# Two transformer layers with windowed and causal attention and routed feed-forward

A Trainium2 kernel in raw Bass, and a series of changes to it. Each change is traced through the code, then its result is given.

The kernel runs two layers, each with modulated normalization, attention over 32 units (2 batches of 16 heads) and a routed feed-forward part, as one hand-synchronized stream per engine. The Tensor engine writes projections, scores, values, gates and feed-forward products into the eight banks of `PS`; the Scalar and Vector engines copy, exponentiate and reduce them, the Pool engine forms the low parts of split operands, and SP loads weights and the per-unit `qk` slots. Attention goes over the scores twice: `maxima_pass` finds each row's maximum, and `values_pass` recomputes the scores keys-major and multiplies the Scalar engine's exponentials of them by the values, four units to a group. Every reuse of a bank or buffer across engines is ordered by counting semaphores such as `st`, `p`, `mod_ps`, `gate_taken` and `v_taken`.

## The inputs

The reference program's inputs, by name, type and shape:

~~~text
L0_attn_x: float32 [2, 512, 256]
L0_attn_w_qkv: float32 [768, 256]
L0_attn_w_out: float32 [256, 256]
L0_ffn_Wg: float32 [16, 256]
L0_ffn_W1: float32 [16, 176, 256]
L0_ffn_W3: float32 [16, 176, 256]
L0_ffn_W2: float32 [16, 256, 176]
L0_ffn_Ws1: float32 [352, 256]
L0_ffn_Ws3: float32 [352, 256]
L0_ffn_Ws2: float32 [256, 352]
L0_c: float32 [2, 256]
L0_wmod: float32 [256, 1536]
L1_attn_Wq: float32 [256, 256]
L1_attn_bq: float32 [256]
L1_attn_Wk: float32 [16, 256]
L1_attn_bk: float32 [16]
L1_attn_Wv: float32 [16, 256]
L1_attn_bv: float32 [16]
L1_attn_Wo: float32 [256, 256]
L1_attn_bo: float32 [256]
L1_ffn_w12: float32 [8, 256, 256]
L1_ffn_w3: float32 [8, 256, 128]
L1_ffn_router_w: float32 [8, 256]
L1_ffn_expert_bias: float32 [8]
L1_ffn_sw1: float32 [1024, 256]
L1_ffn_sw2: float32 [1024, 256]
L1_ffn_sw3: float32 [256, 1024]
L1_c: float32 [2, 256]
L1_wmod: float32 [256, 1536]
~~~

## The kernel

This version passes the check below. Parts that the changes do not touch are left out, as marked.

~~~python
from contextlib import ExitStack
import numpy as np
import concourse.bass as bass
from concourse import mybir
F32 = mybir.dt.float32
F32R = mybir.dt.float32r
I32 = mybir.dt.int32
ACT = mybir.ActivationFunctionType
ALU = mybir.AluOpType
X = mybir.AxisListType.X
P = 128
B, S, D = 2, 512, 256
KC = D // P
NT = S // P
H, DH = 16, 16
UNITS = B * H
WIN = 64
KEYS0 = P + WIN
NEG = -2.0 ** 100
EPS = 1e-5
SCALE = DH ** -0.5
VW = 2 * DH
OC = H * VW // P
ROWS = 4 * DH
ROWSM = ROWS + 2
MAX_BANK = [4, 6]
Y_BANK = [0, 2]
LOGIT_BANK = 5
GATE_BANK = [6, 5]
SLOTS = 4
QUADS = UNITS // SLOTS
BQ = QUADS // B
# ... lines 33 to 37 left out
O_BANK = [6, 7]
SPAN0 = NT * KEYS0
EXPERTS = [16, 8]
INTER = [176, 128]
SHARED = [352, 1024]
SHT = [-(-n // P) for n in SHARED]
TILES = [SHT[l] + EXPERTS[l] * INTER[l] // P for l in range(2)]
GR = 16
EG = P // GR
HALVES = [n // EG for n in EXPERTS]
TW = 2 * D + D
SELK = 32
EARLY = 2
EU = 2 * EARLY
CONSTS = 35
RSQRT_MAGIC = float(0x5F3759DF)
def build(nc, io, out):
    ctx = ExitStack()
    with ctx:
        def sb(name, shape, dt=F32):
            return ctx.enter_context(nc.sbuf_tensor(name, shape, dt))
        def sem(name):
            return ctx.enter_context(nc.semaphore(name))
        PS = ctx.enter_context(nc.psum_tensor("PS", [P, 8, 512], F32))
        q_scr = [nc.dram_tensor(f"q{l}_scr", [UNITS, ROWSM, S], F32, kind="Internal").ap() for l in range(2)]
        k0_scr = nc.dram_tensor("k0_scr", [UNITS, 2, DH, S], F32, kind="Internal").ap()
        k1_scr = nc.dram_tensor("k1_scr", [B, 2, DH, S], F32, kind="Internal").ap()
# ... lines 65 to 116 left out
        V = sb("V", [P, NT, UNITS, DH])
# ... lines 118 to 207 left out
        SPANS = [[(2, TILES[0] // 2)], [(2, SHT[1] // 2), (SHT[1] // 2, TILES[1] // 2)]]
        def routed(l, p, s):
            return 2 * p + s >= SHT[l]
        block = ctx.enter_context(nc.Block())
        def store_maxima(eng, l, b):
            for part, done in ((0, "mhi"), (1, "mlo")):
                eng.wait_ge(at[l][done], b + 1)
                eng.dma_start(q_scr[l][b * H:(b + 1) * H, ROWS + part, :].rearrange("u (t q) -> u t q", q=P),
                              mxT[part][:, b, :].bitcast(F32)).then_inc(at[l][f"mw{b}"], 16)
        @block.sync
        def _(sp):
            def load(name, dst, src):
                sp.dma_start(dst, src).then_inc(loaded[name], 16)
# ... lines 221 to 269 left out
            def load_attention(l):
                for b in range(B):
                    sp.wait_ge(at[l][f"mw{b}"], 16 * 2)
                    for u in range(b * H, (b + 1) * H):
                        load_keys_major(l, u)
# ... lines 275 to 279 left out
            def load_ffn(l, p, s, i):
                if not (isinstance(p, int) and p == 0):
                    sp.wait_ge(ff[l]["split"], 2 * p + s - 1)
                sp.dma_start(fw[s][:, :], io[f"ffn{l}"][bass.ds(i, 1), :, :].rearrange("a p n -> (a p) n"))\
                    .then_inc(ff[l][f"w{s}"], 16)
# ... lines 285 to 319 left out
        def _(pool):
            order = [0]
            def then(ins):
                order[0] += 1
                ins.then_inc(pool_order, 1)
                pool.wait_ge(pool_order, order[0])
# ... lines 326 to 349 left out
            def ge(s, value):
                if not (isinstance(value, int) and value <= 0):
                    pool.wait_ge(s, value)
# ... lines 353 to 359 left out
            def out_low(l, g):
                pool.wait_ge(at[l]["oh"], g + 1)
                b, c = g // BQ, g % BQ
                nc.gpsimd.tensor_tensor(oT[b][1][:, c, :], oN, oT[b][0][:, c, :].bitcast(F32), ALU.subtract)\
                    .then_inc(at[l]["ol"], 1)
            def attention(l):
                if l == 0:
                    pool.wait_ge(v_taken, 2 * B)
                    take_values(0)
                for g in range(QUADS):
                    if l == 0 and g + 1 < QUADS:
                        take_values(g + 1)
                    out_low(l, g)
            def weights_low(l, i, s):
                f = ff[l]
                if isinstance(i, int) and i < 2:
                    pool.wait_ge(f[f"w{s}"], 16)
                    pool.wait_ge(f["hi_w"], i + 1)
                else:
                    pool.wait_ge(f["hi_w"], i + 1)
                nc.gpsimd.tensor_tensor(fwR[s][1], fw[s][:, :], fwR[s][0].bitcast(F32), ALU.subtract)\
                    .then_inc(f["split"], 1)
            def early_unit(l, u, b):
                f = ff[l]
                pool.wait_ge(f["hi"], u + 1)
                nc.gpsimd.tensor_tensor(hidR[b][1], hid[b], hidR[b][0].bitcast(F32), ALU.subtract)\
                    .then_inc(f["early_lo"], 1)
            for l in range(2):
# ... lines 388 to 397 left out
                if TILES[l] % 2:
                    weights_low(l, TILES[l] - 1, 0)
        @block.tensor
        def _(pe):
            def ge(s, value):
                if not (isinstance(value, int) and value <= 0):
                    pe.wait_ge(s, value)
            PASSES = ((0, 0), (0, 1), (1, 0))
            def product(dst, left, right, chunks, **flags):
                n, total = 0, chunks * len(PASSES)
                for c in range(chunks):
                    for a, b in PASSES:
                        ins = nc.tensor.matmul(dst, left(a, c), right(b, c), start=n == 0, stop=n == total - 1)
                        n += 1
                return ins
            def shifts(l, j, bank):
                col = (0, 1, 3, 4)[j // 2] * D + (j % 2) * P
                for k in range(KC):
                    ins = nc.tensor.matmul(PS[:, bank, (l * 8 + j) * B:(l * 8 + j + 1) * B], wmod[l][:, k, col:col + P],
                                           sc[:, l, k, :], start=k == 0, stop=k == KC - 1)
                return ins
# ... lines 419 to 423 left out
            def shifts_rest0():
                pe.wait_ge(loaded["wmod0b"], 16)
                pe.wait_ge(v_taken, 2 * B)
                for j in range(4, 8):
                    ins = shifts(0, j, LOGIT_BANK)
                ins.then_inc(mod_ps, 1)
            def shifts1():
                pe.wait_ge(loaded["wmod1"], 16)
                for j in range(8):
                    ins = shifts(1, j, 7)
                ins.then_inc(mod_ps, 1)
            def gates(l):
                pe.wait_ge(scb_done, l + 1)
                if l == 0:
                    pe.wait_ge(loaded["wmod0b"], 16)
                    pe.wait_ge(v_taken, 2 * B)
                for g in range(2):
                    for b in range(B):
                        col = (2, 5)[g] * D
                        for k in range(KC):
                            ins = nc.tensor.matmul(PS[:, GATE_BANK[l] + g, b * D:(b + 1) * D],
                                                   scb[:, k * B + b, :],
                                                   wmod[l][:, k, col:col + D], start=k == 0, stop=k == KC - 1)
                ins.then_inc(mod_ps, 1)
            def norm_transposes(n):
                for b in range(B):
                    pe.wait_ge(xn_ready[b], n + 1)
                    if n == 0:
                        pe.wait_ge(loaded["ident"], 16)
                    if n == 2 and b == 0:
                        pe.wait_ge(gate_taken, 4)
                    if b == 1 and n < 3:
                        pe.wait_ge((modT_taken, modT_taken, shifts1_taken)[n], (1, 2, 1)[n])
                    for c in range(KC):
                        for t in range(NT):
                            ins = nc.tensor.transpose(PS[:, 4 + 2 * b + c, t * P:(t + 1) * P],
                                                      xnb[b][:, t, c * P:(c + 1) * P], ident[:, :])
                    ins.then_inc(xt_ready, 1)
            norm_transposes(0)
            BANK0 = ((0, 1, 2, 3, 4, 5), (5, 6, 7, 5, 6, 7))
            def project0(b, m):
                if m == 0:
                    pe.wait_ge(hl_ready, 2 * b + 2)
                    pe.wait_ge(wqkv_ready, 1)
                if b and m == 0:
                    pe.wait_ge(v_taken, 2)
                if b and m >= 3:
                    pe.wait_ge(q0F_ready, m - 2)
                bank = BANK0[b][m]
# ... lines 473 to 482 left out
            def project1(b, m):
                if m == 0:
                    pe.wait_ge(hl_ready, 2 * (4 + b) + 2)
                    if b == 0:
                        pe.wait_ge(x_new, 2 * B * 2)
                        pe.wait_ge(loaded["wkv1"], 16)
                        pe.wait_ge(split, 2)
                if b and m >= 2:
                    pe.wait_ge(qF_ready, 3 + m - 1)
                bank = BANKS1[b][m]
                if m < 2:
                    ins = product(PS[:, bank, :], lambda a, c: wq1[a][:, c, m * P:(m + 1) * P],
                                  lambda a, c: hR[a][:, c, b, :], KC)
                elif m == 2:
                    for c in range(KC):
                        ins = nc.tensor.matmul(PS[:, bank, :], wkv1[:, c, 0:P], hF[:, c, b, :],
                                               start=c == 0, stop=c == KC - 1)
                else:
                    for t in range(NT):
                        for c in range(KC):
                            ins = nc.tensor.matmul(PS[:, bank, t * DH:(t + 1) * DH], hF[:, c, b, t * P:(t + 1) * P],
                                                   wkv1[:, c, P:], start=c == 0, stop=c == KC - 1)
                ins.then_inc(proj, 1)
            def scores(l, g, s, b):
                a = at[l]
                u = 4 * g + s
                ge(a["qm"], u + 1)
                if l == 0:
                    k = qkR[0][:, bass.ds(2 + (g - BQ * b) // 2, 1), :].rearrange("p m t -> p (m t)")
                    for t in range(NT):
                        bank, col = 2 * (s % 2) + t // 2, (t % 2) * KEYS0
                        if t % 2 == 0:
                            ge(a["mxd"], 2 * (u - 2) + t // 2 + 1)
                            nc.tensor.matmul(PS[:, bank, 0:2 * KEYS0], identR[:, :], mask0[t // 2], start=True, stop=True)
                        before = WIN * (t > 0)
                        ins = nc.tensor.matmul(PS[:, bank, col + WIN - before:col + KEYS0], qm[s][:, t * P:(t + 1) * P],
                                               k[:, t * P - before:(t + 1) * P], start=False, stop=True,
                                               skip_group_check=True)
                        if t % 2:
                            ins.then_inc(a["s"], 1)
                    return
                ge(a["mxd"], 3 * (u - 1))
                for qt in range(NT):
                    bank, col = BANK1[qt]
                    bank += 3 * (s % 2)
                    diagonal = WIDTH1[qt] - qt * P
                    nc.tensor.matmul(PS[:, bank, col:col + WIDTH1[qt]], qm[s][:, qt * P:(qt + 1) * P],
                                     qkR[0][:, 2, 0:WIDTH1[qt]], start=True, stop=True)
                    ins = nc.tensor.matmul(PS[:, bank, col + qt * P:col + WIDTH1[qt]], identR[:, :],
                                           mask1[:, 0:diagonal], start=False, stop=True, skip_group_check=True)
                    if qt:
                        ins.then_inc(a["s"], 1)
            def max_rows(l, b):
                a = at[l]
                pe.wait_ge(a["mxd"], (2, 3)[l] * H * (b + 1))
                if b:
                    pe.wait_ge(a["mlo"], 1)
                nc.tensor.transpose(PS[0:H * NT, MAX_BANK[l], 0:P], nmx[:, b * H * NT:(b + 1) * H * NT], ident[:, :])\
                    .then_inc(a["mt"], 1)
            def maxima_pass(l, beside):
                pe.wait_ge(consts, CONSTS)
                if l == 0:
                    pe.wait_ge(qlo, 4)
                else:
                    pe.wait_ge(v1_taken, 1)
                for b in range(B):
                    pe.wait_ge(qhi, (4, 6)[b] if l == 0 else 4 * B + 3 * (b + 1))
                    for s in range(SLOTS):
                        scores(l, BQ * b, s, b)
                        for work in beside[b][s]:
                            work()
                    if b:
                        if l:
                            pe.wait_ge(v1_taken, 2)
                        max_rows(l, 0)
                        if l == 0:
                            pe.wait_ge(qhi, 4 * B)
                    with pe.Fori(BQ * b + 1, BQ * (b + 1)) as g:
                        for s in range(SLOTS):
                            scores(l, g, s, b)
                max_rows(l, 1)
            def keys_major(l, u):
                a = at[l]
                s, b = u % SLOTS, u // H
                pe.wait_ge(a[f"qk{s}"], (48, 16)[l] * (u // SLOTS + 1))
                if u >= 2:
                    pe.wait_ge(a["p"], u - 1)
                if l == 0:
                    for kb in range(NT):
                        bank, col = 2 * (s % 2) + kb // 2, (kb % 2) * KEYS0
                        if kb % 2 == 0:
                            nc.tensor.matmul(PS[:, bank, 0:2 * KEYS0], identR[:, :], mask0T, start=True, stop=True)
                        ins = nc.tensor.matmul(PS[:, bank, col:col + KEYS0], qk[s][:, S + WIN + kb * P:S + WIN + (kb + 1) * P],
                                               qk[s][:, kb * P:kb * P + KEYS0], start=False, stop=True,
                                               skip_group_check=True)
                    ins.then_inc(a["st"], 1)
                    return
                for kb in ORDER1:
                    n = (NT - kb) * P
                    bank, col = 3 * (s % 2) + START1[kb] // S, START1[kb] % S
                    nc.tensor.matmul(PS[:, bank, col:col + n], k1[:, b, kb * P:(kb + 1) * P], qk[s][:, kb * P:S],
                                     start=True, stop=True)
                    ins = nc.tensor.matmul(PS[:, bank, col:col + P], identR[:, :], mask1T, start=False, stop=True,
                                           skip_group_check=True)
                ins.then_inc(a["st"], 1)
            def values(l, g):
# ... lines 589 to 594 left out
                for kb in range(NT):
                    for s in range(SLOTS):
                        slot = SLOTS * (g % 2) + s
                        if l == 0:
                            col, n = kb * KEYS0, min(KEYS0, S - kb * P)
                            v = Vs[slot][:, kb, :]
                        else:
                            col, n = START1[kb], S - kb * P
                            v = V1[:, kb, g // BQ, :]
                        ins = nc.tensor.matmul(PS[s * VW:(s + 1) * VW, O_BANK[g % 2], kb * P:kb * P + n], v,
                                               probs[l][slot][:, col:col + n],
                                               start=kb == 0, stop=kb == NT - 1, skip_group_check=True,
                                               tile_position=(0, s * VW))
                ins.then_inc(a["o"], 1)
            def project_out(l, b, chunks, first, tiles=range(NT)):
                for t in tiles:
                    dst = PS[:, Y_BANK[b] + t // 2, (t % 2) * D:(t % 2 + 1) * D]
                    for c in chunks:
                        for i, (a, w) in enumerate(PASSES):
                            start = first and c == chunks[0] and i == 0
                            ins = nc.tensor.matmul(dst, oT[b][a][:, c, t * P:(t + 1) * P], wout[l][w][:, c, :],
                                                   start=start, stop=c == OC - 1 and i == len(PASSES) - 1,
                                                   skip_group_check=not first)
                    if t % 2 and chunks[-1] == OC - 1:
                        ins.then_inc(y_ps, 1)
            def values_pass(l):
                for s in range(2):
                    keys_major(l, s)
                if l == 0:
                    shifts_rest0()
                    gates(0)
                pe.wait_ge(at[l]["mlo"], B)
                if l == 0:
                    pe.wait_ge(gate_taken, 2)
                for s in range(2, SLOTS):
                    keys_major(l, s)
                for g in range(1, QUADS):
                    keys_major(l, SLOTS * g)
                    keys_major(l, SLOTS * g + 1)
                    values(l, g - 1)
                    keys_major(l, SLOTS * g + 2)
                    keys_major(l, SLOTS * g + 3)
                values(l, QUADS - 1)
                pe.wait_ge(split, (1, 3)[l])
                pe.wait_ge(at[l]["ol"], BQ)
                project_out(l, 0, range(OC), True, (0,))
            def next0(*ms):
                return [lambda m=m: project0(1, m) for m in ms]
            for m in range(6):
                project0(0, m)
            maxima_pass(0, ([next0(m) for m in range(4)], [next0(4), [], next0(5), []]))
            values_pass(0)
            def out_projection(l):
                zero(*range(Y_BANK[1], Y_BANK[1] + 2))
                project_out(l, 0, range(OC), True, range(1, NT))
                pe.wait_ge(at[l]["ol"], QUADS - 1)
                project_out(l, 1, range(OC - 1), False)
                pe.wait_ge(at[l]["ol"], QUADS)
                project_out(l, 1, range(OC - 1, OC), False)
            def logits(l):
                E = EXPERTS[l]
                pe.wait_ge(loaded[f"wg{l}"], 16)
                for b in range(B):
                    pe.wait_ge(h_ready[b], 2 * (2 * l + 1) + 2)
                    for t in range(NT):
                        for c in range(KC):
                            ins = nc.tensor.matmul(PS[:, LOGIT_BANK, (b * NT + t) * E:(b * NT + t + 1) * E],
                                                   hF[:, c, b, t * P:(t + 1) * P], wg[l][:, c, :],
                                                   start=c == 0, stop=c == KC - 1)
                ins.then_inc(lg_ps, 1)
            def combine_rows(l):
                pe.wait_ge(cp_ready, l + 1)
                for b in range(B):
                    for t in range(NT):
                        ins = nc.tensor.transpose(PS[0:SELK, 6 + b, t * P:(t + 1) * P], cparts[:, b, t, :], ident[:, :])
                    ins.then_inc(cT_ps, 1)
            def combine_table(l, h):
                for b in range(B):
                    if h == 0:
                        pe.wait_ge(cT_ready, 2 * l + 2)
                    else:
                        pe.wait_ge(cB_ready, b + 1)
                    nc.tensor.matmul(PS[:, 6 + b, :], cselR[:, h, :], cT[:, b, :], start=True, stop=True)\
                        .then_inc(cB_ps, 1)
            def zero(*banks):
                for bank in banks:
                    nc.tensor.matmul(PS[:, bank, :], zeroR[:, :], maskR[:, 0:S], start=True, stop=True)
            def ffn(l):
                f = ff[l]
                pe.wait_ge(hl_ready, 2 * (2 * (2 * l + 1) + 1) + 2)
                def down(p, s, b):
                    u = 4 * p + 2 * s + b
                    if isinstance(u, int) and u < EU:
                        ge(f["early_lo"], u + 1)
                    else:
                        ge(f["lo"], u + 1 - EU)
                    for t in range(NT):
                        for i, (a, w) in enumerate(PASSES):
                            ins = nc.tensor.matmul(PS[:, 2 * b + t // 2, (t % 2) * D:(t % 2 + 1) * D],
                                                   hidR[b][a][:, t * P:(t + 1) * P], fwR[s][w][:, 2 * D:],
                                                   start=False, stop=True, skip_group_check=True)
                    ins.then_inc(f["w2"], 1)
                def up(p, s, b):
# ... lines 698 to 700 left out
                    for i, name in enumerate("gu"):
                        if i == 0:
                            ge(f["silu"], u)
                        elif isinstance(u, int) and u == 0:
                            pe.wait_ge((z_ready, ez_ready)[l], l + 1)
                        elif isinstance(u, int) and u <= EU:
                            ge(f["early_hid"], u)
                        else:
                            ge(f["gu"], u - EU)
                        product(PS[:, 4 + i, :], lambda a, c: fwR[s][a][:, i * D + c * P:i * D + (c + 1) * P],
                                lambda a, c: hR[a][:, c, b, :], KC).then_inc(f[name], 1)
                def pair(p):
                    for s in range(2):
                        up(p, s, 0)
                        if s == 1:
                            down(p, 0, 1)
                        else:
                            down(p - 1, 1, 1)
                        up(p, s, 1)
# ... lines 720 to 736 left out
                down(1, 0, 1)
                up(1, 1, 1)
                down(1, 1, 0)
                with pe.Fori(2, TILES[l] // 2) as p:
                    pair(p)
                p = TILES[l] // 2
                if TILES[l] % 2:
                    up(p, 0, 0)
                    down(p - 1, 1, 1)
                    up(p, 0, 1)
                    down(p, 0, 0)
                    down(p, 0, 1)
                else:
                    down(p - 1, 1, 1)
            out_projection(0)
            norm_transposes(1)
            zero(0, 1, 2, 3)
            logits(0)
            ffn(0)
            shifts1()
            gates(1)
            norm_transposes(2)
            for m in range(4):
                project1(0, m)
            maxima_pass(1, ([[lambda m=m: project1(1, m)] for m in range(4)], [[]] * SLOTS))
            pe.wait_ge(k1_loaded, 16 * 2 * B)
            values_pass(1)
            out_projection(1)
            norm_transposes(3)
            zero(0, 1, 2, 3)
            logits(1)
            ffn(1)
        @block.scalar
        def _(act):
            def ge(s, value):
                if not (isinstance(value, int) and value <= 0):
                    act.wait_ge(s, value)
            act.wait_ge(loaded["ct"], 16)
            nc.scalar.activation(sc[:, :, :, :], ct[:, :, :, :], ACT.Silu).then_inc(sc_done, 1)
            def gates(l):
                act.wait_ge(mod_ps, (3, 5)[l])
                bank = GATE_BANK[l]
                for g in range(2):
                    nc.scalar.activation(gate[:, l, g, :, :].rearrange("p b d -> p (b d)"), PS[:, bank + g, :],
                                         ACT.Copy, scale=2.0).then_inc(gate_taken, 1)
# ... lines 782 to 809 left out
            def mask_first(l, b):
                act.wait_ge(qhi, (0, 4 * B)[l] + (4, 3)[l] * b + 2)
                act.wait_ge(loaded["headmask"], 16)
                for s in range(SLOTS):
                    mask_q(l, b, BQ * b, s)
            def mask_rest(l, b):
                with act.Fori(BQ * b + 1, BQ * (b + 1)) as g:
                    for s in range(SLOTS):
                        mask_q(l, b, g, s)
            def max_high(l, b):
                a = at[l]
                act.wait_ge(a["mt"], b + 1)
                nc.scalar.activation(mxT[0][:, b, :], PS[0:H * NT, MAX_BANK[l], 0:P], ACT.Copy).then_inc(a["mhi"], 1)
                if b:
                    store_maxima(act, l, b)
            def take_v(b):
                for i in range(2):
                    act.wait_ge(proj, 6 * b + 4 + i + 1)
                    for j in range(2):
                        ins = nc.scalar.activation(
                            V[:, 2 * i + j, b * H:(b + 1) * H, 0:DH],
                            PS[:, 4 + 2 * b + i, j * D:(j + 1) * D].rearrange("p (h d) -> p h d", d=DH), ACT.Copy)
                    ins.then_inc(v_taken, 1)
            for m in range(4):
                act.wait_ge(proj, m + 1)
                nc.scalar.activation(qkR[0][:, m, :], PS[:, m, :], ACT.Copy, scale=SCALE if m < 2 else 1.0).then_inc(qhi, 1)
            mask_first(0, 0)
            take_v(0)
            for m in range(4):
                act.wait_ge(proj, 6 + m + 1)
                nc.scalar.activation(q0F[:, m, :], PS[:, (5, 6, 7, 5)[m], :], ACT.Copy, scale=SCALE if m < 2 else 1.0)\
                    .then_inc(q0F_ready, 1)
            mask_rest(0, 0)
            act.wait_ge(at[0]["s"], 2 * H)
            def q0_high(ms):
                for m in ms:
                    act.wait_ge(scr0_written[m], 16 * (4, 2)[m // 2])
                    act.wait_ge(q0F_ready, m + 1)
                    nc.scalar.activation(qkR[0][:, m, :], q0F[:, m, :], ACT.Copy).then_inc(qhi, 1)
            q0_high(ORDER0[1][:2])
            mask_first(0, 1)
            q0_high(ORDER0[1][2:])
            take_v(1)
            max_high(0, 0)
            mask_rest(0, 1)
            max_high(0, 1)
            def exponentials(l, u):
                a = at[l]
                g, h, slot = u // SLOTS, u % 2, u % (2 * SLOTS)
                if g >= 2 and u % SLOTS == 0:
                    act.wait_ge(a["o"], g - 1)
                act.wait_ge(a["st"], u + 1)
                if l == 0:
                    nc.scalar.activation(
                        probs[l][slot][:, 0:SPAN0].rearrange("p (a k) -> p a k", k=2 * KEYS0),
                        PS[:, 2 * h:2 * h + 2, 0:2 * KEYS0], ACT.Exp)\
                        .then_inc(a["p"], 1)
                    return
                flat = PS[:, 3 * h:3 * h + 3, :].rearrange("p a q -> p (a q)")
                nc.scalar.activation(probs[l][slot][:, 0:SPAN1], flat[:, 0:SPAN1], ACT.Exp).then_inc(a["p"], 1)
            def attention(l):
                if l == 0:
                    act.wait_ge(split, 3)
                for u in range(UNITS):
                    exponentials(l, u)
                    if l == 0 and u == 1:
                        gates(0)
            attention(0)
            def take_rows(l):
                for b in range(B):
                    act.wait_ge(cT_ps, 2 * l + b + 1)
                    nc.scalar.activation(cT[:, b, :], PS[0:SELK, 6 + b, :], ACT.Copy).then_inc(cT_ready, 1)
            def take_table(l):
                for i in range(HALVES[l] * B):
                    act.wait_ge(cB_ps, l * HALVES[0] * B + i + 1)
                    nc.scalar.activation(cB[i % B][i // B], PS[:, 6 + i % B, :], ACT.Copy).then_inc(cB_ready, 1)
            def weights_high(l, p, s):
                f = ff[l]
                i = 2 * p + s
                ge(f[f"w{s}"], 16 * (p + 1))
                if isinstance(i, int) and i < 2:
                    if l:
                        act.wait_ge(ff[0]["w2"], 2 * TILES[0])
                else:
                    ge(f["w2"], 2 * (i - 1))
                nc.scalar.activation(fwR[s][0], fw[s][:, :], ACT.Copy).then_inc(f["hi_w"], 1)
            def ffn(l):
                f = ff[l]
                def silu(u, b):
                    ge(f["g"], u + 1)
                    nc.scalar.activation(gact[b], PS[:, 4, :], ACT.Silu).then_inc(f["silu"], 1)
                def high(u, b):
                    ge(f["w2"], u - 1)
                    nc.scalar.activation(hidR[b][0], hid[b], ACT.Copy).then_inc(f["hi"], 1)
                def early_unit(u, b):
                    ge(f["early_hid"], u - 1)
                    silu(u, b)
                    ge(f["early_hid"], u + 1)
                    high(u, b)
                def unit(u, b, routed):
                    if isinstance(u, int) and u < EU + B:
                        ge(f["early_hid"], u - 1)
                    else:
                        ge(f["gu"], u - 1 - EU)
                    silu(u, b)
                    if routed:
                        ge(f["hid"], u + 1 - 2 * SHT[l])
                    else:
                        ge(f["gu"], u + 1 - EU)
                    high(u, b)
                def pair(p, one, following, kind=None, beside=(None, None)):
                    for s in range(2):
                        for b in range(B):
                            u = 4 * p + 2 * s + b
                            if one is unit:
                                unit(u, b, routed(l, p if kind is None else kind, s))
                            else:
                                one(u, b)
                            if s == 0 and beside[b]:
                                beside[b](l)
                            if b == 0 and (one is unit or s == 1) and (s == 0 or following):
                                weights_high(l, p + s, 1 - s)
                pair(0, early_unit, True)
                pairs = TILES[l] // 2
                pair(1, unit, True, beside=(take_rows, take_table))
                for start, end in SPANS[l]:
                    with act.Fori(start, end - (end == pairs)) as p:
                        pair(p, unit, True, start)
                pair(pairs - 1, unit, TILES[l] % 2)
                if TILES[l] % 2:
                    for b in range(B):
                        unit(4 * pairs + b, b, True)
            for i in range(2):
                weights_high(0, 0, i)
# ... lines 944 to 948 left out
            nc.scalar.activation(modT[:, 1, :, :].rearrange("p j b -> p (j b)"), PS[:, 7, 8 * B:2 * 8 * B], ACT.Copy)\
                .then_inc(shifts1_taken, 1)
            gates(1)
            norm(2)
            act.wait_ge(loaded["bq"], 16)
# ... lines 954 to 956 left out
            def take_q1(b, m):
                act.wait_ge(proj, 6 * B + 4 * b + m + 1)
                bank = ((0, 1, 2), (7, 6, 7))[b][m]
                bias, scale = (bqs[:, m:m + 1], SCALE) if m < KC else (bk[:, :], 1.0)
                nc.scalar.activation(qF[:, m, :], PS[:, bank, :], ACT.Identity, bias=bias, scale=scale).then_inc(qF_ready, 1)
            def q1_high(b, m):
                act.wait_ge(qF_ready, 3 * b + m + 1)
                nc.scalar.activation(qkR[0][:, m, :], qF[:, m, :], ACT.Copy).then_inc(qhi, 1)
            for m in range(3):
# ... lines 966 to 990 left out
        def _(dve):
            order = [0]
            def then(ins):
                order[0] += 1
                ins.then_inc(dve_order, 1)
                dve.wait_ge(dve_order, order[0])
            def ge(s, value):
                if not (isinstance(value, int) and value <= 0):
                    dve.wait_ge(s, value)
            tt, ts, stt = nc.vector.tensor_tensor, nc.vector.tensor_scalar, nc.vector.scalar_tensor_tensor
            dve.wait_ge(sc_done, 1)
            def spread_silu(l):
                nc.vector.tensor_copy(scb[:, :, :], sc[:, l, :, :].rearrange("p k b -> p (k b)").unsqueeze(2)
                                      .to_broadcast([P, KC * B, P])).then_inc(scb_done, 1)
            def statistics(b, tiles):
                for t in tiles:
                    ins = nc.vector.bn_stats(stats[:, b, t, :], x[:, b, t, :])
                ins.then_inc(stats_done, 1)
                def aggregate(count):
                    dve.wait_ge(stats_done, count)
                    for t in tiles:
                        ins = nc.vector.bn_aggr(mv[:, b, t, :], stats[:, b, t, :])
                    ins.then_inc(mv_done, 1)
# ... lines 1014 to 1045 left out
            def first_modulation():
                dve.wait_ge(mod_ps, 1)
                then(nc.vector.tensor_copy(flatT[:, 0:4 * B], PS[:, 7, 0:4 * B]))
                scales = modT[:, 0, 2:4, :]
                ts(scales, scales, 1.0, None, ALU.add).then_inc(modT_taken, 1)
                dve.wait_ge(modT_taken, 1)
            def modulation_rest0():
                dve.wait_ge(mod_ps, 2)
                then(nc.vector.tensor_copy(flatT[:, 4 * B:8 * B], PS[:, LOGIT_BANK, 4 * B:8 * B]))
                scales = modT[:, 0, 6:8, :]
                ts(scales, scales, 1.0, None, ALU.add).then_inc(modT_taken, 1)
                dve.wait_ge(modT_taken, 2)
            def modulation1():
                dve.wait_ge(shifts1_taken, 1)
                for j in (2, 6):
                    scales = modT[:, 1, j:j + 2, :]
                    ts(scales, scales, 1.0, None, ALU.add).then_inc(modT_taken, 1)
                dve.wait_ge(modT_taken, 4)
            def gate_steps(l):
                g = gate[:, l, :, :, :].rearrange("p g b d -> p (g b d)")
                dve.wait_ge(gate_taken, 2 * (l + 1))
                then(ts(gsign, g, 0.0, 0.5, ALU.is_ge, ALU.subtract))
                then(stt(g, g, -1.0, g, ALU.mult, ALU.max))
                then(stt(g, g, 0.5, gsign, ALU.max, ALU.mult))
# ... lines 1070 to 1073 left out
            def maxima(l, g, s):
# ... lines 1075 to 1077 left out
                if l == 0:
                    for i in range(2):
                        ge(a["s"], 2 * u + i + 1)
                        nc.vector.tensor_reduce(nmx[:, bass.ds(NT * u + 2 * i, 2)],
                                                PS[:, 2 * h + i, 0:2 * KEYS0].rearrange("p (t k) -> p t k", k=KEYS0),
                                                X, ALU.max, negate=True).then_inc(a["mxd"], 1)
                    return
                for bank, qt, k, w in ((0, 0, 2, 2 * P), (1, 2, 1, 3 * P), (2, 3, 1, 4 * P)):
                    ge(a["s"], 3 * u + bank + 1)
                    nc.vector.tensor_reduce(nmx[:, bass.ds(NT * u + qt, k)],
                                            PS[:, 3 * h + bank, 0:k * w].rearrange("p (t k) -> p t k", k=w),
                                            X, ALU.max, negate=True).then_inc(a["mxd"], 1)
            def max_low(l, b):
                a = at[l]
                dve.wait_ge(a["mhi"], b + 1)
                tt(mxT[1][:, b, :], PS[0:H * NT, MAX_BANK[l], 0:P], mxT[0][:, b, :].bitcast(F32), ALU.subtract)\
                    .then_inc(a["mlo"], 1)
# ... lines 1095 to 1112 left out
            def maxima_first(l, b):
                for s in range(SLOTS):
                    maxima(l, BQ * b, s)
            def maxima_rest(l, b):
                with dve.Fori(BQ * b + 1, BQ * (b + 1)) as g:
                    for s in range(SLOTS):
                        maxima(l, g, s)
            def outputs_pass(l):
                for g in range(QUADS):
                    outputs(l, g)
# ... lines 1123 to 1138 left out
            outputs_pass(0)
            def gated(l, which, banks, done, count):
                n = 2 * l + which
                aggregate = None
                for k in range(2 * B):
                    b, i = k // 2, k % 2
                    dve.wait_ge(done, count(b, i))
                    y = PS[:, banks[b] + i, :].rearrange("p (t d) -> p t d", d=D)
                    tmp = ytmp[:, 2 * i:2 * i + 2, :]
# ... lines 1148 to 1164 left out
            def add_attention(l):
                gated(l, 0, Y_BANK, y_ps, lambda b, i: 4 * l + 2 * b + i + 1)
            def early_product(l, u):
                f = ff[l]
                ge(f["early_lo"], u - 1)
                dve.wait_ge(f["silu"], u + 1)
                dve.wait_ge(f["u"], u + 1)
                tt(hid[u % 2], gact[u % 2], PS[:, 5, :], ALU.mult).then_inc(f["early_hid"], 1)
# ... lines 1173 to 1193 left out
            def router0():
                E, G, T = EXPERTS[0], 4, B * NT
# ... lines 1196 to 1216 left out
            def router1():
                E, T = EXPERTS[1], B * NT
# ... lines 1219 to 1232 left out
            def ffn(l):
                f = ff[l]
                def unit(u, b, half):
                    if isinstance(u, int) and u < EU + B:
                        dve.wait_ge(f["early_lo"], u - 1)
                    ge(f["silu"], u + 1)
                    ge(f["u"], u + 1)
                    tt(hid[b] if half is None else gu[b], gact[b], PS[:, 5, :], ALU.mult).then_inc(f["gu"], 1)
                    if half is not None:
                        ge(f["gu"], u + 1 - EU)
                        tt(hid[b], gu[b], cB[b][half], ALU.mult).then_inc(f["hid"], 1)
                    ge(f["hi"], u + 1)
                    tt(hidR[b][1], hid[b], hidR[b][0].bitcast(F32), ALU.subtract).then_inc(f["lo"], 1)
                def pair(p, kind):
                    for s in range(2):
                        half = (s + SHT[l]) % HALVES[l] if routed(l, kind, s) else None
                        for b in range(B):
                            if half is not None and isinstance(p, int) and b == 0:
                                dve.wait_ge(cB_ready, sum(HALVES[:l + 1]) * B)
                            unit(4 * p + 2 * s + b, b, half)
                pair(1, 1)
                dve.wait_ge(cB_ready, sum(HALVES[:l + 1]) * B)
                for start, end in SPANS[l]:
                    with dve.Fori(start, end) as p:
                        pair(p, start)
                if TILES[l] % 2:
                    for b in range(B):
                        unit(4 * (TILES[l] // 2) + b, b, (TILES[l] - 1 - SHT[l]) % HALVES[l])
                dve.wait_ge(f["lo"], 2 * TILES[l] - EU)
                gated(l, 1, (0, 2), f["w2"], lambda b, i: 2 * TILES[l] - 1 + b)
# ... lines 1263 to 1271 left out
            def q1_low(b):
                for m in range(3):
                    dve.wait_ge(qhi, 4 * B + 3 * b + m + 1)
                    tt(qkR[1][:, m, :], qF[:, m, :], qkR[0][:, m, :].bitcast(F32), ALU.subtract).then_inc(qlo, 1)
            def take_v1(b):
                dve.wait_ge(proj, 6 * B + 4 * b + 4)
                tt(V1[:, :, b, 0:DH], PS[:, (3, 6)[b], 0:NT * DH].rearrange("p (t d) -> p t d", d=DH),
                   bv[:, :].unsqueeze(1).to_broadcast([P, NT, DH]), ALU.add).then_inc(v1_taken, 1)
# ... lines 1280 to 1311 left out
def chunked_T(w):
    return np.ascontiguousarray(w.T.reshape(KC, P, w.shape[0]))
def by_output_rows(w):
    w = np.pad(w.T.reshape(H, DH, D), ((0, 0), (0, VW - DH), (0, 0)))
    return np.ascontiguousarray(w.reshape(OC, P, D))
# ... lines 1317 to 1324 left out
def kernel(**inputs):
# ... lines 1326 to 1329 left out
    arrays = {
# ... lines 1331 to 1336 left out
        "wkv1": chunked_T(np.concatenate([np.tile(i["L1_attn_Wk"], (P // DH, 1)), i["L1_attn_Wv"]], 0)),
        "wout1": by_output_rows(i["L1_attn_Wo"]),
        "wg0": chunked_T(i["L0_ffn_Wg"]), "wg1": chunked_T(i["L1_ffn_router_w"]),
        "bq": np.ascontiguousarray(i["L1_attn_bq"].reshape(KC, P).T), "bk": np.tile(i["L1_attn_bk"], P // DH).reshape(P, 1),
# ... lines 1341 to 1349 left out
    io = {k: nc.dram_tensor(f"in_{k}", v.shape, F32, kind="ExternalInput").ap() for k, v in arrays.items()}
    out = nc.dram_tensor("out", (B * S, D), F32, kind="ExternalOutput").ap()
# ... lines 1352 to 1355 left out
~~~

## The check

Each version is built for the chip and then run in the instruction-level simulator with its race detector on. The run must end, and the outputs must be finite and agree with the reference within bounds. A version can fail by a data race (a PSUM bank conflict among them), a semaphore race, a deadlock, NaN or inf, wrong values, a read of memory that it has not written, or a refusal by the build. The simulator fills memory that was never written with NaN and refuses most reads of bytes that still belong to an earlier tile.

## Change 1, to the kernel above

~~~diff
--- before.py
+++ after.py
@@ -869,6 +869,7 @@
                 nc.scalar.activation(probs[l][slot][:, 0:SPAN1], flat[:, 0:SPAN1], ACT.Exp).then_inc(a["p"], 1)
             def attention(l):
                 if l == 0:
+                    gates(0)
                     act.wait_ge(split, 3)
                 for u in range(UNITS):
                     exponentials(l, u)
~~~

The Scalar engine's attention(0) gains a call of gates(0) before its wait on split, and the call after the second exponentials stays. Two things are to be checked: whether the waits on gate_taken in norm_transposes and gate_steps still stand for the copies they are meant to cover, and whether all Scalar writes of gate for layer 0 are finished before gate_steps(0) rewrites it in place.

Scalar `gates(0)` raises `gate_taken` once per copy, two per call, and its only wait is `act.wait_ge(mod_ps, (3, 5)[l])`. Two calls bring the count to 4 within layer 0. The 4 that `norm_transposes(2)` and `gate_steps(1)` wait for is then met before `gates(1)` has copied banks 5 and 6. That is a fault, but it lies behind the whole of layer 0.

`gate_steps(0)` waits for 2, which the first call alone supplies. The second call, after the second `exponentials`, writes both halves of `gate` for layer 0 again. Between the calls the Scalar engine waits for `split` 3, `st` 1, `st` 2 and `mod_ps` 3. None of these is raised by the first pair of copies, and no printed Scalar line waits on `gate_taken`. The second call's first copy therefore rewrites `gate` with nothing ordering it after the first call's copy, and the race detector rejects that write. Equal values rewritten on one engine would not harm a chip by themselves, but the raw copy is equally unordered against the Vector engine's steps that read and rewrite `gate`.

Verdict: it fails with a data race.

Result: the version failed with a data race.

~~~text
RaceCondition: Single-core race (core 0)
WRITE(gate) without proper synchronization with prior op WRITE(gate) which is Activation instruction #69, but this WRITE is only synchronized with Activation instructions through #66.
Prior Instruction I-3572 : ACT Activation wait:S[mod_ps]>=3 out=[dt.float32@gate_set:[[2048, 128], [1, 512]]] in=[dt.float32@PS_set+3072:[[4096, 128], [1, 512]], 0, 2, 0] func=ActivationFunctionType.Copy  update:S[gate_taken]++1
Current Instruction I-3580 : ACT Activation wait:S[mod_ps]>=3 out=[dt.float32@gate_set:[[2048, 128], [1, 512]]] in=[dt.float32@PS_set+3072:[[4096, 128], [1, 512]], 0, 2, 0] func=ActivationFunctionType.Copy  update:S[gate_taken]++1
~~~

## Change 2, to the kernel above

This one passes the check and is taken as given; some later changes start from it.

~~~diff
--- before.py
+++ after.py
@@ -503,6 +503,9 @@
                             ins = nc.tensor.matmul(PS[:, bank, t * DH:(t + 1) * DH], hF[:, c, b, t * P:(t + 1) * P],
                                                    wkv1[:, c, P:], start=c == 0, stop=c == KC - 1)
                 ins.then_inc(proj, 1)
+            def filler(count, bank):
+                for _ in range(count):
+                    nc.tensor.matmul(PS[:, bank, :], zeroR[:, :], maskR[:, 0:S], start=True, stop=True)
             def scores(l, g, s, b):
                 a = at[l]
                 u = 4 * g + s
~~~

## Change 3, on top of change 2

~~~diff
--- before.py
+++ after.py
@@ -549,6 +549,12 @@
                 else:
                     pe.wait_ge(v1_taken, 1)
                 for b in range(B):
+                    if b and l == 0:
+                        pe.wait_ge(v_taken, 2)
+                        filler(8, 4)
+                    elif b:
+                        pe.wait_ge(qF_ready, 6)
+                        filler(9, 7)
                     pe.wait_ge(qhi, (4, 6)[b] if l == 0 else 4 * B + 3 * (b + 1))
                     for s in range(SLOTS):
                         scores(l, BQ * b, s, b)
@@ -563,6 +569,8 @@
                     with pe.Fori(BQ * b + 1, BQ * (b + 1)) as g:
                         for s in range(SLOTS):
                             scores(l, g, s, b)
+                if l:
+                    filler(7, 7)
                 max_rows(l, 1)
             def keys_major(l, u):
                 a = at[l]
@@ -621,11 +629,13 @@
                     if t % 2 and chunks[-1] == OC - 1:
                         ins.then_inc(y_ps, 1)
             def values_pass(l):
-                for s in range(2):
-                    keys_major(l, s)
                 if l == 0:
                     shifts_rest0()
                     gates(0)
+                else:
+                    filler(10, 7)
+                for s in range(2):
+                    keys_major(l, s)
                 pe.wait_ge(at[l]["mlo"], B)
                 if l == 0:
                     pe.wait_ge(gate_taken, 2)
@@ -654,6 +664,7 @@
                 project_out(l, 1, range(OC - 1), False)
                 pe.wait_ge(at[l]["ol"], QUADS)
                 project_out(l, 1, range(OC - 1, OC), False)
+                filler(30, 7)
             def logits(l):
                 E = EXPERTS[l]
                 pe.wait_ge(loaded[f"wg{l}"], 16)
@@ -758,6 +769,7 @@
             ffn(0)
             shifts1()
             gates(1)
+            filler(7, 5)
             norm_transposes(2)
             for m in range(4):
                 project1(0, m)
@@ -872,11 +884,10 @@
                 nc.scalar.activation(probs[l][slot][:, 0:SPAN1], flat[:, 0:SPAN1], ACT.Exp).then_inc(a["p"], 1)
             def attention(l):
                 if l == 0:
+                    gates(0)
                     act.wait_ge(split, 3)
                 for u in range(UNITS):
                     exponentials(l, u)
-                    if l == 0 and u == 1:
-                        gates(0)
             attention(0)
             def take_rows(l):
                 for b in range(B):
~~~

Filler matmuls are added at six points of the Tensor stream, and in layer 0 both sides of gates(0) move ahead of the first keys_major and exponentials. Two things are to be checked: whether the Tensor and Scalar engines reach gates(0) with no wait that depends on later work, and whether bank 5 keeps the result of gates(1) past filler(7, 5) until the Scalar engine has copied it.

On the Tensor engine `shifts_rest0` and `gates(0)` wait for `wmod0b`, `scb_done` 1 and `v_taken` 2 * B = 4. The Scalar engine runs `take_v(0)` and `take_v(1)`, two increments each, before `attention(0)`, and none of these waits names `st` or `p`. Scalar `gates(0)` waits for `mod_ps` 3, which Tensor `gates(0)` raises ahead of the first `keys_major`. Its two copies bring `gate_taken` to 2 for `values_pass(0)`, so the move holds.

`GATE_BANK[1]` is 5, so `gates(1)` fills banks 5 and 6, and its last matmul raises `mod_ps` to 5. The Scalar copy of bank 5 waits for exactly that count. `filler(7, 5)` follows with seven `start=True` matmuls over all 512 columns of bank 5 and holds no wait; the wait on `gate_taken` 4 stands behind it, in `norm_transposes(2)`. Nothing orders the copy against the seven writes. The Trainium skill's page "PSUM — Partial Sum Buffer" says that two engines on one bank and quadrant collide and the read returns wrong data; a filler that lands first has already replaced the gates.

Verdict: it fails with a data race.

Result: the version failed with a data race.

~~~text
PsumBankConflict: PSUM bank conflict (core 0): Activation READ(PS) and the earlier PE WRITE(PS) both use PSUM bank 5, partitions 0-31, and nothing orders them: the earlier instruction is PE instruction #2065 and engine Activation is only synchronized with PE instructions through #2058. Two engines may not access one 2048-byte PSUM bank within the same 32-partition quadrant at the same time, reads included and whether or not their bytes overlap (here partitions 0-127 on PE and 0-127 on Activation): the bank is one single-ported RAM per partition and the hardware does not arbitrate. On trn2 the NEFF runs to completion and NRT reports TRAINIUM_NC_ERROR_TYPE_PSUM_COLLISION (NRT_EXEC_COMPLETED_WITH_ERR, code 1004), a colliding read can return corrupted data and a colliding Activation or DVE write is mostly dropped; measured for every pairing of a PE write, an Activation read or write and a DVE read or write in one block, clean across quadrants and across banks. Order the two with a semaphore wait, or put them on different banks. (neuron-cc's scheduler fences such pairs, in a pass concourse does not run; Tile serializes the accesses to each PSUM bank.)
[cut]
~~~

## Change 4, on top of change 2

~~~diff
--- before.py
+++ after.py
@@ -549,6 +549,12 @@
                 else:
                     pe.wait_ge(v1_taken, 1)
                 for b in range(B):
+                    if b and l == 0:
+                        pe.wait_ge(v_taken, 2)
+                        filler(8, 4)
+                    elif b:
+                        pe.wait_ge(qF_ready, 6)
+                        filler(9, 7)
                     pe.wait_ge(qhi, (4, 6)[b] if l == 0 else 4 * B + 3 * (b + 1))
                     for s in range(SLOTS):
                         scores(l, BQ * b, s, b)
@@ -563,6 +569,8 @@
                     with pe.Fori(BQ * b + 1, BQ * (b + 1)) as g:
                         for s in range(SLOTS):
                             scores(l, g, s, b)
+                if l:
+                    filler(7, 7)
                 max_rows(l, 1)
             def keys_major(l, u):
                 a = at[l]
@@ -621,11 +629,13 @@
                     if t % 2 and chunks[-1] == OC - 1:
                         ins.then_inc(y_ps, 1)
             def values_pass(l):
-                for s in range(2):
-                    keys_major(l, s)
                 if l == 0:
                     shifts_rest0()
                     gates(0)
+                else:
+                    filler(10, 7)
+                for s in range(2):
+                    keys_major(l, s)
                 pe.wait_ge(at[l]["mlo"], B)
                 if l == 0:
                     pe.wait_ge(gate_taken, 2)
@@ -654,6 +664,7 @@
                 project_out(l, 1, range(OC - 1), False)
                 pe.wait_ge(at[l]["ol"], QUADS)
                 project_out(l, 1, range(OC - 1, OC), False)
+                filler(30, 7)
             def logits(l):
                 E = EXPERTS[l]
                 pe.wait_ge(loaded[f"wg{l}"], 16)
@@ -758,6 +769,7 @@
             ffn(0)
             shifts1()
             gates(1)
+            filler(7, 4)
             norm_transposes(2)
             for m in range(4):
                 project1(0, m)
@@ -872,11 +884,10 @@
                 nc.scalar.activation(probs[l][slot][:, 0:SPAN1], flat[:, 0:SPAN1], ACT.Exp).then_inc(a["p"], 1)
             def attention(l):
                 if l == 0:
+                    gates(0)
                     act.wait_ge(split, 3)
                 for u in range(UNITS):
                     exponentials(l, u)
-                    if l == 0 and u == 1:
-                        gates(0)
             attention(0)
             def take_rows(l):
                 for b in range(B):
~~~

Filler matmuls are added at six points of the Tensor stream, and in layer 0 both sides of gates(0) move ahead of the first keys_major and exponentials. Two things are to be checked: whether bank 4 holds nothing still to be read when filler(7, 4) follows gates(1), and whether the moved gates(0) waits on mod_ps and gate_taken can all be met in the new order.

In `ffn(0)` bank 4 takes the first product of each `up`, and Scalar `silu` reads it. `TILES[0]` is 3 + 22 = 25, so the last unit is 49. The last `down` waits for `lo` 49 + 1 - EU = 46, and the Vector `unit` raises that 46th `lo` only after its wait for `silu` 50. Every read of bank 4 is over before `shifts1` starts. `gates(1)` fills banks 5 and 6, so `filler(7, 4)` overwrites a spent product. The transposes into bank 4 follow on the same engine, where, by the Trainium skill's page "TensorE: Matmul & The Clock Gate", matmuls complete in program order.

Tensor `gates(0)` now waits only for loads, `scb_done` 1 and `v_taken` 4, and both `take_v` calls precede `attention(0)` on the Scalar engine. It raises `mod_ps` to 3 before any `keys_major`, so Scalar `gates(0)` proceeds with `st` still 0. Its single call raises `gate_taken` to 2, which `values_pass(0)` awaits; `gates(1)` makes it 4 for `norm_transposes(2)`. The other fillers write banks 4 and 7 behind `v_taken` 2, `qF_ready` 6 and, for `filler(30, 7)`, `ol` at `QUADS`, which Pool `out_low` raises only after `oh` of the last group.

Verdict: it passes the check.

Result: the version passed the check.

## Change 5, on top of change 4

~~~diff
--- before.py
+++ after.py
@@ -549,12 +549,6 @@
                 else:
                     pe.wait_ge(v1_taken, 1)
                 for b in range(B):
-                    if b and l == 0:
-                        pe.wait_ge(v_taken, 2)
-                        filler(8, 4)
-                    elif b:
-                        pe.wait_ge(qF_ready, 6)
-                        filler(9, 7)
                     pe.wait_ge(qhi, (4, 6)[b] if l == 0 else 4 * B + 3 * (b + 1))
                     for s in range(SLOTS):
                         scores(l, BQ * b, s, b)
~~~

The two fillers at the head of each second batch in maxima_pass are removed, together with their waits on v_taken and qF_ready. Two things are to be checked: whether take_v(0) has finished with bank 4 before max_rows(0, 0) writes it, and whether take_q1 has finished with bank 7 before the later filler(7, 7) writes it, by the waits that remain.

`take_v(0)` reads banks 4 and 5 and raises `v_taken` after each, so 2 means both reads are over. In the first batch's round of `maxima_pass(0)`, right after the first `scores`, `next0(0)` runs `project0(1, 0)`, whose line under `if b and m == 0:` waits for `v_taken` 2. `max_rows(0, 0)` is issued in the second batch's round, further down the same Tensor stream. Batch 1's projections use banks 5, 6 and 7 and layer 0 scores use banks 0 to 3, so bank 4 has no other reader when `max_rows` writes it.

`take_q1(1, m)` reads banks 7, 6 and 7 and raises `qF_ready` to 4, 5 and 6. The second round of `maxima_pass(1)` keeps its wait for `qhi` 4 * 2 + 3 * 2 = 14, eight counts from layer 0 and six from `q1_high`. `q1_high(1, 2)` itself waits for `qF_ready` 6, so 14 cannot be reached before bank 7 has been copied. Layer 1 `maxima` reads banks 0 to 5 and `max_rows` uses bank 6, so `filler(7, 7)` meets no reader.

Verdict: it passes the check.

Result: the version passed the check.

## Change 6, on top of change 4

~~~diff
--- before.py
+++ after.py
@@ -769,7 +769,6 @@
             ffn(0)
             shifts1()
             gates(1)
-            filler(7, 4)
             norm_transposes(2)
             for m in range(4):
                 project1(0, m)
~~~

The seven filler matmuls into bank 4 between gates(1) and norm_transposes(2) are removed. Two things are to be checked: whether the wait on gate_taken in norm_transposes(2) protects the gate results in banks 5 and 6 without them, and whether the last silu read of bank 4 in ffn(0) is ordered before the transposes that write that bank.

`gates(1)` leaves its halves in banks 5 and 6. The Scalar engine raises `gate_taken` once per copy: 2 in `gates(0)`, then 3 and 4 in `gates(1)`. `norm_transposes(2)` waits for 4 under `if n == 2 and b == 0:`, ahead of the batch 0 transposes into banks 4 and 5 and the batch 1 transposes into banks 6 and 7. Both gate copies are complete before any transpose is issued. Bank 7, the result of `shifts1`, has its own wait on `shifts1_taken` for `b == 1`. The removed matmuls carried neither a wait nor an increment.

Bank 4 is read last by `silu` of unit 49, since `TILES[0]` is 25 with two units per tile. The Vector `unit` for 49 waits for `silu` 50 before it raises `lo` for the 46th time. The Tensor engine's final `down(p, 0, 1)` in `ffn(0)` waits for `lo` 49 + 1 - 4 = 46. The Tensor stream therefore passes the end of `ffn(0)` only after all fifty reads of bank 4, and the transposes come later in that stream.

Verdict: it passes the check.

Result: the version passed the check.

## Change 7, to the kernel above

~~~diff
--- before.py
+++ after.py
@@ -872,8 +872,6 @@
                     act.wait_ge(split, 3)
                 for u in range(UNITS):
                     exponentials(l, u)
-                    if l == 0 and u == 1:
-                        gates(0)
             attention(0)
             def take_rows(l):
                 for b in range(B):
~~~

The Scalar engine's call of gates(0) after the second exponentials of layer 0 is removed. Two things are to be checked: whether gate_taken still reaches the 2 that values_pass(0) and gate_steps(0) wait for, and whether the layer 0 part of gate is written from banks 6 and 7 before values reuses those banks.

`gate_taken` is raised only in Scalar `gates`, two per call. The one call left is `gates(1)`, which stands behind `attention(0)` and the Scalar engine's layer 0 feed-forward work, so throughout layer 0 the count is 0. On the Tensor engine `values_pass(0)` issues `keys_major` for units 0 and 1, which brings `st` to 2, then `shifts_rest0` and `gates(0)`, and stops at `pe.wait_ge(gate_taken, 2)`.

The gate products lie in banks 6 and 7. `values(0, 0)` would write bank 6, but it stands behind the stopped wait, so nothing overwrites them; equally, no copy moves them into `gate`.

The circle then closes. The Scalar engine finishes `exponentials` for units 0 and 1 with `st` 1 and 2. Unit 2 waits for `st` 3, which only `keys_major(0, 2)` raises. That call is behind the Tensor wait for `gate_taken` 2, and the only increments left are in `gates(1)`, behind the Scalar wait for `st` 3. `gate_steps(0)` on the Vector engine also waits for 2 and cannot go on.

Verdict: it deadlocks.

Result: the version deadlocked.

~~~text
DeadlockException: Deadlock detected!
simulate(): machine quiescent with 26 timeline(s) still parked — deadlock:
  core 0 I-1089: parked on SemWait { wait: SyncWait { sync_type: semaphore, id: 134, ant_name: Some("gate_taken"), wait_mode: sem_ge_imm, wait_value: Some(2), wait_reg: None }, receive_overhead_ns: 12 }
  core 0 I-149: parked on SemWait { wait: SyncWait { sync_type: semaphore, id: 183, ant_name: Some("at0_st"), wait_mode: sem_ge_imm, wait_value: Some(3), wait_reg: None }, receive_overhead_ns: 0 }
  core 0 I-3577: parked on SemWait { wait: SyncWait { sync_type: semaphore, id: 183, ant_name: Some("at0_st"), wait_mode: sem_ge_imm, wait_value: Some(3), wait_reg: None }, receive_overhead_ns: 8 }
[cut]
~~~

## Change 8, on top of change 2

~~~diff
--- before.py
+++ after.py
@@ -563,6 +563,8 @@
                     with pe.Fori(BQ * b + 1, BQ * (b + 1)) as g:
                         for s in range(SLOTS):
                             scores(l, g, s, b)
+                if l:
+                    filler(7, 7)
                 max_rows(l, 1)
             def keys_major(l, u):
                 a = at[l]
@@ -626,6 +628,10 @@
                 if l == 0:
                     shifts_rest0()
                     gates(0)
+                else:
+                    filler(10, 7)
+                for s in range(2):
+                    keys_major(l, s)
                 pe.wait_ge(at[l]["mlo"], B)
                 if l == 0:
                     pe.wait_ge(gate_taken, 2)
@@ -758,6 +764,7 @@
             ffn(0)
             shifts1()
             gates(1)
+            filler(7, 5)
             norm_transposes(2)
             for m in range(4):
                 project1(0, m)
@@ -872,6 +879,7 @@
                 nc.scalar.activation(probs[l][slot][:, 0:SPAN1], flat[:, 0:SPAN1], ACT.Exp).then_inc(a["p"], 1)
             def attention(l):
                 if l == 0:
+                    gates(0)
                     act.wait_ge(split, 3)
                 for u in range(UNITS):
                     exponentials(l, u)
~~~

Fillers are added in three places, a second loop of keys_major for the first two units follows the first in values_pass, and attention(0) gains an earlier gates(0). Two things are to be checked: whether st counts each unit's scores once, with no rewrite of a bank that exponentials is reading, and whether bank 5 keeps the result of gates(1) past filler(7, 5) until it is copied.

Each `keys_major` call raises `st` once. In layer 0 the first loop brings it to 2, and the repeat of units 0 and 1 brings it to 4, so unit 2 of `exponentials`, waiting for 3, would take unit 0's scores. The repeat also rewrites banks 0 to 3 with no wait on `p`, since `u >= 2` is false. `filler(7, 5)` overwrites bank 5 ahead of the wait on `gate_taken` in `norm_transposes(2)`, a fault of layer 1.

An operand breaks earlier. Units 0 and 4 share `qk[0]`, and each load adds 48 to `qk0`. The first `keys_major(0, 0)` raises `st` to 1, unit 0's count and the first sign that slot 0 has been read, so SP, whose loading lines are left out, may refill the slot for unit 4. The repeated call waits for `qk0` 48, long met, and reads `qk[0]` while that DMA writes it. This precedes the Scalar faults: the Scalar engine, released by `mod_ps` 3, still has two gate copies before `exponentials`, and its second `gates(0)` stands after unit 1.

Verdict: it fails with a data race.

Result: the version failed with a data race.

~~~text
RaceCondition: Single-core race (core 0)
READ(qk_slot0) without proper synchronization with prior op WRITE(qk_slot0) that updates at0_qk0 to 64, but this READ only waited on at0_qk0 >= 48. The prior op is SDMA packets on HWDGE queue of SP (qSPDynamicHW) engines 0,1,2,3,4,5,6,7,8,9,10 (#61 on engine 0).
Prior Instruction I-141 :  SP DMACopy wait:S[at0_st]>=1 out=[dt.float32@qk_slot0_set:[[1088, 66], [1, 512]]] in=[dt.float32@q0_scr_set+135168:[[512, 66], [1, 512]]] queue=qSPDynamicHW mode=Copy oob_is_err=True cce_op=AluOpType.bypass single_packet=False ant_dge_precooked=True  update:S[at0_qk0]+=16
[cut]
~~~
